# A change to a kernel

A Trainium2 kernel in raw Bass. Each change is traced through the code before it is run; then its result is given, and at the end why.

## The inputs

From the reference program:

~~~python
kernel_name = 'mk_adaln_d1_jaxref_r8_4a8789'
_drawn_inputs = setup_inputs
def setup_inputs(seed: int=0):
    np.random.seed(seed)
    _w = jnp.asarray
    def _L0_attn_setup():
        import jax, jax.numpy as jnp
        import numpy as np
        N_HEAD = 16
        key = jax.random.key(seed)
        k1, k2, k3 = jax.random.split(key, 3)
        B, T, C = (4, 256, 256)
        x = jax.random.normal(k1, (B, T, C), dtype=jnp.float32)
        w_attn = jax.random.normal(k2, (C, 3 * C), dtype=jnp.float32) * (1.0 / np.sqrt(C))
        b_attn = jnp.zeros((3 * C,), dtype=jnp.float32)
        w_proj = jax.random.normal(k3, (C, C), dtype=jnp.float32) * (1.0 / np.sqrt(C))
        b_proj = jnp.zeros((C,), dtype=jnp.float32)
        return {'x': x, 'w_attn': w_attn, 'b_attn': b_attn, 'w_proj': w_proj, 'b_proj': b_proj}
    _L0_attn_in = _L0_attn_setup()
    def _L0_ffn_setup():
        import jax, jax.numpy as jnp
        import numpy as np
        GROUP_SIZE = 64
        def ternary_quant(w_fp32, g=GROUP_SIZE):
            w = w_fp32.astype(jnp.bfloat16)
            w_g = w.reshape(-1, g)
            scale = jnp.clip(jnp.mean(jnp.abs(w_g), axis=-1, keepdims=True), 1e-08, None)
            q = jnp.clip(jnp.round(w_g / scale), -1, 1)
            w_hat = (q * scale).reshape(w.shape)
            return w + jax.lax.stop_gradient(w_hat - w)
        def rms_norm(x):
            eps = jnp.finfo(x.dtype).eps.astype(jnp.float32)
            xf = x.astype(jnp.float32)
            inv = jax.lax.rsqrt(jnp.mean(xf * xf, axis=-1, keepdims=True) + eps)
            return (xf * inv).astype(x.dtype)
        key = jax.random.key(seed)
        k1, k2, k3 = jax.random.split(key, 3)
        B, S, D = (2, 256, 256)
        H = 4 * D
        x = jax.random.normal(k1, (B, S, D), dtype=jnp.float32).astype(jnp.bfloat16)
        w_gate_up = jax.random.normal(k2, (2 * H, D), dtype=jnp.float32) * 0.02
        w_proj = jax.random.normal(k3, (D, H), dtype=jnp.float32) * 0.02
        return {'x': x, 'w_gate_up': w_gate_up, 'w_proj': w_proj}
    _L0_ffn_in = _L0_ffn_setup()
    _L0_c = _w((lambda *s: np.random.randn(*s).astype(np.float32) * 0.05)(4, 256))
    _L0_wmod = _w((lambda *s: np.random.randn(*s).astype(np.float32) * 0.05)(256, 6 * 256) * 256 ** (-0.5))
    _d = {'L0_attn_x': _L0_attn_in['x'], 'L0_attn_w_attn': _L0_attn_in['w_attn'], 'L0_attn_b_attn': _L0_attn_in['b_attn'], 'L0_attn_w_proj': _L0_attn_in['w_proj'], 'L0_attn_b_proj': _L0_attn_in['b_proj'], 'L0_ffn_w_gate_up': _L0_ffn_in['w_gate_up'], 'L0_ffn_w_proj': _L0_ffn_in['w_proj'], 'L0_c': _L0_c, 'L0_wmod': _L0_wmod}
    _x0 = _d['L0_attn_x']
    _d['L0_attn_x'] = jax.random.normal(jax.random.fold_in(jax.random.key(seed), 1), (4, 256, 256), dtype=_x0.dtype)
    del _x0
    return _d
def setup_inputs(seed=0):
    import zlib
    import numpy as np
    out = dict(_drawn_inputs(seed))
    spreads = {'L0_attn_b_attn': (0.0, 0.293), 'L0_attn_b_proj': (0.0, 0.303)}
    factors = {}
    for name, (base, spread) in spreads.items():
        noise = np.random.default_rng([zlib.crc32(name.encode()), seed]).standard_normal(out[name].shape)
        drawn = base * np.exp(spread * noise) if base else spread * noise
        out[name] = jnp.asarray(drawn.astype(out[name].dtype))
    for name, factor in factors.items():
        out[name] = (out[name] * factor).astype(out[name].dtype)
    return out
~~~

## The kernel

This version passes the check below. Parts that the changes do not touch are left out, as marked.

~~~python
from contextlib import ExitStack
import concourse.bass as bass
from concourse import mybir
F32 = mybir.dt.float32
F32R = mybir.dt.float32r
BF16 = mybir.dt.bfloat16
U16 = mybir.dt.uint16
ALU = mybir.AluOpType
ACT = mybir.ActivationFunctionType
AX = mybir.AxisListType
P = 128
BANK = 512
H = 16
# ... lines 14 to 19 left out
NU = H // 2
NRING = 3
NX = 2
QCH = 3
def plan(B, HT):
# ... lines 25 to 50 stand in the diff
        steps += [gu[0], ("pv", i, 1)]
        if ok(i + 2):
            steps.append(("v", i + 2))
        steps.append(gu[1])
        if ok(i + 1):
# ... lines 56 to 62 stand in the diff
    steps += [("gu", B - 1, u) for u in range(HT // 2)] + [("down", B - 1), ("ss", B - 1)]
    return [s for s in steps if s]
def number(steps, kinds):
    return {s: n for n, s in enumerate(s for s in steps if s[0] in kinds)}
def adaln_block(nc, x, w_attn, b_attn, w_proj, b_proj, w_gate_up, w_down, c, wmod, out):
    B, T, C = x.shape
    D = C // H
    CT = C // P
    QB = T // P
    HID = w_down.shape[1]
    HT = HID // P
    GT = 2 * HT
    GU = HT // 2
# ... lines 76 to 78 left out
    KX = KS + SHIFT_PARTS
    NQ = GT * C + CT * HID
    QW = NQ // QCH
# ... lines 82 to 89 stand in the diff
            return ctx.enter_context(nc.sbuf_tensor(name, shape, dt))
        def sem(name):
            return ctx.enter_context(nc.semaphore(name))
        xs = sb("xs", [P, B, QB, C])
        c_sb = sb("c_sb", [B, C])
        wat = sb("wat", [P, CT, 3 * C])
        wpr = sb("wpr", [P, CT, C])
        bqk_rows = sb("bqk_rows", [2, C])
        bqk_by_channel = sb("bqk_by_channel", [2, C])
        bqk = sb("bqk", [P, CT, 2])
        bv = sb("bv", [P, C])
        bpr = sb("bpr", [P, C])
        wguT = sb("wguT", [P, CT, 2 * HID], F32R)
        wdnT = sb("wdnT", [P, HT, C], F32R)
# ... lines 104 to 108 left out
        ident = sb("ident", [P, P])
        ident16 = sb("ident16", [P, P], BF16)
        maskq = sb("maskq", [P, 2, P], BF16)
# ... lines 112 to 118 stand in the diff
        gate = sb("gate", [P, B, 2, C])
        bnst = sb("bnst", [P, QB, 6])
        stat = sb("stat", [P, QB, 2])
# ... lines 122 to 125 left out
        qk32 = sb("qk32", [P, 2 * CT, T])
        qkp = sb("qkp", [P, 3, 2 * CT, T], BF16)
# ... lines 128 to 137 left out
        x1 = [sb(f"x1_{i}", [P, QB, C]) for i in range(2)]
# ... lines 139 to 143 left out
        with ExitStack() as start:
# ... lines 145 to 151 left out
            grow = early("grow", [B, 3, 2 * C])
        probs = sb("probs", [P, NU, UW])
        hb = sb("hb", [P, HT, T])
        hsq = sb("hsq", [P, HT, T])
        hp = sb("hp", [P, 2, HT, T], F32R)
        h2p = sb("h2p", [P, 2, CT, T], F32R)
        qst.append(sb("qst1", [KX, H, T], BF16))
# ... lines 159 to 166 stand in the diff
        const_zero, const_ready, vz_zero, ones_ready = (
            sem(n) for n in ("const_zero", "const_ready", "vz_zero", "ones_ready"))
        ring_full, bank_full = sem("ring_full"), sem("bank_full")
        ring_free = [sem(f"ring_free{i}") for i in range(NRING)]
        bank_free = [sem(f"bank_free{i}") for i in range(NX)]
        csil_ready, grow_ready = sem("csil_ready"), sem("grow_ready")
        wb_ready, wmask_ready, wsign_ready, wmag_ready, what_ready, wq_ready = (
# ... lines 174 to 182 stand in the diff
            sem(n) for n in ("silu_ready", "hhi_ready", "hlo_ready", "sq_ready", "rinv_ready",
                             "out_ready", "out_sent"))
        def ring(*step):
            return U[RING[step] % NRING]
        def bank(*step):
            return X[BANKS[step] % NX]
        def frees(*step):
            if step in RING:
                return ring_free[RING[step] % NRING]
            return bank_free[BANKS[step] % NX]
        def filled(eng, *step):
            if step in RING:
                eng.wait_ge(ring_full, RING[step] + 1)
            else:
                eng.wait_ge(bank_full, BANKS[step] + 1)
        def read(eng, *step):
            if step in RING:
                eng.wait_ge(frees(*step), RING[step] // NRING + 1)
            else:
                eng.wait_ge(frees(*step), BANKS[step] // NX + 1)
# ... lines 203 to 223 stand in the diff
                sp.wait_ge(parts_out, 16 * 3 * (b + 1))
# ... lines 225 to 239 stand in the diff
                for i in range(SHIFT_PARTS):
                    sp.dma_start(qst[b % 2][KS + i:KS + i + 1, :, :], mparts[:, i, :]).then_inc(shift_in, 16)
# ... lines 242 to 250 stand in the diff
                    write_parts(i + 2)
                if i >= 2:
                    send_out(i - 2)
# ... lines 254 to 256 left out
                    send_shift(i + 1)
            for b in range(B - 2, B):
                send_out(b)
# ... lines 260 to 266 stand in the diff
            for m in (ident, ident16):
                nc.gpsimd.affine_select(out=m[:, :], in_=m[:, :], compare_op=ALU.not_equal, fill=1.0, base=0,
                                        pattern=[[-1, P]], channel_multiplier=1).then_inc(const_ready, 1)
            nc.gpsimd.affine_select(out=maskq[:, :, :], in_=maskq[:, :, :], compare_op=ALU.is_ge, fill=MASKED, base=0,
# ... lines 271 to 291 stand in the diff
                pool.wait_ge(pool_step, b + 1)
                for q in range(QB):
                    nc.gpsimd.tensor_tensor(xr[:, q, :], xs[:, b, q, :], gbp[:, :], ALU.add).then_inc(xr_ready, 1)
            def scaled(i):
                mask = wmask[:, i * QW:(i + 1) * QW].rearrange("p (g n) -> p g n", n=GROUP)
                pool.wait_ge(wmask_ready, i + 1)
                nc.gpsimd.tensor_tensor(mask, mask, wscale[:, i * QG:(i + 1) * QG].unsqueeze(2).to_broadcast([P, QG, GROUP]),
                                        ALU.mult).then_inc(wmag_ready, 1)
            def hidden_low(b, u):
                n = GU * b + u
                pool.wait_ge(hhi_ready, n + 1)
                nc.gpsimd.tensor_tensor(hp[:, 1, 2 * u:2 * u + 2, :], hb[:, 2 * u:2 * u + 2, :],
                                        hp[:, 0, 2 * u:2 * u + 2, :].bitcast(F32), ALU.subtract).then_inc(hlo_ready, 1)
            def less_weights(i):
                cols = slice(i * QW, (i + 1) * QW)
                pool.wait_ge(what_ready, i + 1)
                nc.gpsimd.tensor_tensor(wmask[:, cols], wmask[:, cols], wb[:, cols], ALU.subtract)\
                    .then_inc(wmin_ready, 1)
            def square_sum(b, u):
                n = GU * b + u
                pool.wait_ge(sq_ready, n + 1)
                if u >= 2:
                    pool.wait_ge(sum_ready, GU * b + u - 1)
                if u >= 1:
                    nc.gpsimd.tensor_tensor(hsq[:, 0:2, :], hsq[:, 0:2, :], hsq[:, 2 * u:2 * u + 2, :],
                                            ALU.add).then_inc(sum_ready, 1)
                if u == GU - 1:
                    pool.wait_ge(sum_ready, GU * b + u)
                    nc.gpsimd.tensor_tensor(hsq[:, 0, :], hsq[:, 0, :], hsq[:, 1, :], ALU.add).then_inc(sum_ready, 1)
# ... lines 321 to 325 left out
            def rsqrt2(b):
                rsqrt(xn2_var, b + 1, rstd, vareps, rstd2_ready)
# ... lines 328 to 334 left out
            pool.wait_ge(rstd_ready, 2)
            pool.wait_ge(vz_zero, 2)
            nc.gpsimd.memset(kst[1][KS:KX, :, :], 1.0).then_inc(ones_ready, 1)
            pool.wait_ge(ones_ready, 2)
# ... lines 339 to 346 stand in the diff
                    rsqrt1(i + 3)
                residual(i)
                if i == 0:
# ... lines 350 to 383 stand in the diff
                nc.scalar.activation(dst.rearrange("p (d h) -> p d h", h=H), src.rearrange("p (h d) -> p d h", d=D),
                                     ACT.Copy).then_inc(done, 1)
            act.wait_ge(bqk_in, 16)
            by_channel(bqk_by_channel[:, :], bqk_rows[:, :], bqk_ordered)
            act.wait_ge(wqk_in, 16)
# ... lines 389 to 398 left out
            def modulated1(b):
                if b == 0:
                    read(act, "modc", 0)
                else:
                    filled(act, "v", b - 1)
                modulated("trA", b, 2, 0, (hT,))
            def modulated2(b):
# ... lines 406 to 408 left out
                modulated("tr2", b, 6, 4, (h2, h2p[:, 0, :, :]))
            def qk(b):
                filled(act, "qk", b)
# ... lines 412 to 428 stand in the diff
                    filled(act, "pv", b - 1, u // (NU // CT))
                nc.scalar.activation(probs[:, u, :], ring("st", b, u)[:, :, :].rearrange("p a n -> p (a n)")[:, 0:UW],
                                     ACT.Exp, scale=SCALE).then_inc(frees("st", b, u), 1)
# ... lines 432 to 448 left out
            def weight_signs(i):
                cols = slice(i * QW, (i + 1) * QW)
                act.wait_ge(wb_ready, i + 1)
                nc.scalar.activation(wsign[:, cols], wb[:, cols], ACT.Sign).then_inc(wsign_ready, 1)
            def weights(n):
# ... lines 454 to 458 left out
                else:
                    dst = wdnT[:, 2 * (n - 8):2 * (n - 8) + 2, :]
                    src = src.rearrange("p (a n) -> p a n", n=C)
                nc.scalar.activation(dst, src, ACT.Copy).then_inc(frees("wT", n), 1)
            modulated1(0)
            qk(0)
            modulated1(1)
# ... lines 466 to 485 stand in the diff
                        weights(2 * u - 1)
# ... lines 487 to 492 stand in the diff
                        silu(i - 1, u)
                        hidden_high(i - 1, u - 1)
                    hidden_high(i - 1, GU - 1)
# ... lines 496 to 505 left out
        def _(dve):
            steps = [0]
            def link(*instructions):
                for ins in instructions:
# ... lines 510 to 519 stand in the diff
                                            ALU.subtract, ALU.mult).then_inc(done, 1)
            def csil_columns():
                filled(dve, "modT")
                nc.vector.tensor_copy(bqk[:, :, :], bank("modT")[:, CT * B:CT * B + 2 * CT].rearrange("p (t s) -> p t s", s=2))
                nc.vector.tensor_copy(csT[:, :, :], bank("modT")[:, 0:CT * B].rearrange("p (t b) -> p t b", b=B))\
                    .then_inc(frees("modT"), 1)
# ... lines 526 to 531 left out
            def gates():
                filled(dve, "grow")
                raw = bank("grow")[0:B, :]
                sgn, mag, res = grow[:, 0, :], grow[:, 1, :], grow[:, 2, :]
                link(nc.vector.tensor_scalar(sgn, raw, 0.0, 2.0, ALU.is_ge, ALU.mult))
                nc.vector.scalar_tensor_tensor(mag, sgn, -1.0, raw, ALU.add, ALU.mult).then_inc(frees("grow"), 1)
                read(dve, "grow")
                link(nc.vector.tensor_scalar_max(mag, mag, 0.25))
                nc.vector.scalar_tensor_tensor(res, sgn, -1.0, mag, ALU.add, ALU.mult).then_inc(grow_ready, 1)
# ... lines 541 to 551 left out
            def threshold(i):
                mag = wmask[:, i * QW:(i + 1) * QW].rearrange("p (g n) -> p g n", n=GROUP)
                thr = wthr[:, i * QG:(i + 1) * QG]
                nc.vector.tensor_tensor(mag, mag, thr.unsqueeze(2).to_broadcast([P, QG, GROUP]),
                                        ALU.is_gt).then_inc(wmask_ready, 1)
            def signed(i):
                w = wmask[:, i * QW:(i + 1) * QW]
                dve.wait_ge(wsign_ready, i + 1)
                dve.wait_ge(wmag_ready, i + 1)
                nc.vector.tensor_tensor(w, w, wsign[:, i * QW:(i + 1) * QW], ALU.mult).then_inc(what_ready, 1)
            def plus_weights(i):
                w = wmask[:, i * QW:(i + 1) * QW]
                dve.wait_ge(wmin_ready, i + 1)
                nc.vector.tensor_tensor(w, w, wb[:, i * QW:(i + 1) * QW], ALU.add).then_inc(wq_ready, 1)
            def layernorm1(b):
                dve.wait_ge(x_in[b], 16)
                if b >= 1:
# ... lines 569 to 579 stand in the diff
                    filled(dve, "pv", b - 2, CT - 1)
                for kb in range(QB):
                    dst = vz[b % 2][:, kb, :, :].rearrange("p (j a) n -> p j (a n)", a=2)
                    src = bank("v", b)[:, kb * C:(kb + 1) * C].rearrange("p (j a n) -> p j a n", a=2, n=D)
                    bias = bv[:, :].rearrange("p (j a n) -> p j a n", a=2, n=D)
                    for a in range(2):
                        last = nc.vector.tensor_tensor(dst[:, :, 48 * a:48 * a + D], src[:, :, a, :], bias[:, :, a, :],
                                                       ALU.add)
# ... lines 588 to 603 stand in the diff
                    filled(dve, "maxT", b - 1)
                r = ring("m", b, u)
                nc.vector.tensor_reduce(nmax[:, 1, 2 * u:2 * u + 2], r[:, 0, :].rearrange("p (h n) -> p h n", n=T),
                                        axis=AX.X, op=ALU.max, negate=True)
                nc.vector.tensor_reduce(nmax[:, 0, 2 * u:2 * u + 2], r[:, 1, 0:2 * P].rearrange("p (h n) -> p h n", n=P),
                                        axis=AX.X, op=ALU.max, negate=True).then_inc(frees("m", b, u), 1)
            def shifts(b):
# ... lines 611 to 615 left out
                dve.wait_ge(shift_ready, b + 1)
                nc.vector.tensor_tensor(mparts[:, 1, :], m, mparts[:, 0, :], ALU.subtract).then_inc(frees("maxT", b), 1)
            def y(b, t):
                filled(dve, "pv", b, t)
                if b >= 1 and t == 0:
                    filled(dve, "wo", b - 1)
                link(nc.vector.reciprocal(rden[:, :], bank("pv", b, t)[:, T:2 * T]))
                nc.vector.tensor_tensor(yT[:, t, :], bank("pv", b, t)[:, 0:T], rden[:, :], ALU.mult)\
# ... lines 624 to 629 stand in the diff
                last.then_inc(frees("wo", b), 1)
# ... lines 631 to 644 stand in the diff
                    dve.wait_ge(sq_ready, GU * (b - 1) + u + 1)
                    dve.wait_ge(hlo_ready, GU * (b - 1) + u + 1)
                nc.vector.tensor_tensor(hb[:, 2 * u:2 * u + 2, :].rearrange("p a n -> p (a n)"), sg[:, u % 2, :],
                                        ring("gu", b, u)[:, 1, :], ALU.mult).then_inc(frees("gu", b, u), 1)
            def mean_square(b):
                filled(dve, "ss", b)
                nc.vector.tensor_scalar(ms[:, :], bank("ss", b)[:, 0:QB], 1.0 / HID, RMS_EPS, ALU.mult, ALU.add)\
                    .then_inc(frees("ss", b), 1)
            def output(b):
                filled(dve, "down", b)
                dve.wait_ge(rinv_ready, b + 1)
                last = [nc.vector.scalar_tensor_tensor(att[:, q, :], bank("down", b)[:, q * C:(q + 1) * C],
                                                       rinv[:, q:q + 1], gate[:, b, 1, :], ALU.mult, ALU.mult)
                        for q in range(QB)][-1]
                last.then_inc(frees("down", b), 1)
                read(dve, "down", b)
                if b >= 1:
                    dve.wait_ge(out_sent, 16 * b)
                nc.vector.tensor_tensor(ob[:, :, :], att[:, :, :], x1[b % 2][:, :, :], ALU.add).then_inc(out_ready, 1)
# ... lines 664 to 673 left out
            for n in range(3):
                part(1, n)
            values(1)
            for u in range(NU):
                maxima(0, u)
            shifts(0)
            magnitudes(0)
# ... lines 681 to 698 stand in the diff
                        signed(0)
# ... lines 700 to 720 stand in the diff
                    hidden(i - 1, 1)
# ... lines 722 to 748 stand in the diff
                    nc.tensor.transpose(bank("modT")[:, t * B:(t + 1) * B], c_sb[:, t * P:(t + 1) * P], ident[0:B, 0:B])
                for t in range(CT):
                    last = nc.tensor.transpose(bank("modT")[:, CT * B + 2 * t:CT * B + 2 * t + 2], bqk_by_channel[:, t * P:(t + 1) * P],
                                               ident[0:2, 0:2])
                return last
            def mod_columns(n):
# ... lines 755 to 759 left out
                for j in range(2):
                    for t in range(CT):
                        o = bank("modc", n)[:, (CT * j + t) * B:(CT * j + t + 1) * B]
                        for k in range(CT):
                            first = (3 * n + j) * C + t * P
                            last = mm(o, wmod_sb[:, k, first:first + P], csT[:, k, :], start=(k == 0), stop=(k == CT - 1))
                return last
            def gate_rows():
                pe.wait_ge(gates_in, 16)
                for n, j in enumerate((2, 5)):
                    for k in range(CT):
# ... lines 771 to 779 stand in the diff
                    for q in range(QB):
                        last = nc.tensor.transpose(bank(step, b)[:, t * T + q * P:t * T + (q + 1) * P],
                                                   xn[:, q, t * P:(t + 1) * P], ident[:, :])
# ... lines 783 to 793 left out
            def v(b):
                if b == 0:
                    pe.wait_ge(wv_in, 16)
                for q in range(QB):
                    for k in range(CT):
                        last = mm(bank("v", b)[:, q * C:(q + 1) * C], hT[:, k, q * P:(q + 1) * P], wat[:, k, 2 * C:3 * C],
                                  start=(k == 0), stop=(k == CT - 1))
# ... lines 801 to 807 stand in the diff
                mm(r[:, 0, :].rearrange("p (a n) -> p a n", n=T)[:, :, P:T], ident16[:, :], maskq[:, :, :],
                   start=False, stop=True)
                for a in range(2):
# ... lines 811 to 817 left out
                    last = nc.tensor.transpose(bank("maxT", b)[0:H, q * P:(q + 1) * P], nmax[:, q, :], ident[:, :])
# ... lines 819 to 861 left out
            def gate_up(b, u):
# ... lines 863 to 866 left out
                for g in range(2):
                    for i in range(2):
                        col = g * HID + (2 * u + i) * P
                        for n in range(2 * CT):
                            last = mm(ring("gu", b, u)[:, g, i * T:(i + 1) * T], wguT[:, n % CT, col:col + P],
                                      h2p[:, n // CT, n % CT, :], start=(n == 0), stop=(n == 2 * CT - 1))
                return last
            def down(b):
# ... lines 875 to 892 stand in the diff
                    if n < 8:
                        g, t = divmod(n, CT)
                        src = (4 * g + i) * C + t * P
                        pe.wait_ge(wq_ready, 1 if g < 2 else 2)
                    else:
                        src = GT * C + (i % 2) * HID + (2 * (n - 8) + i // 2) * P
                        pe.wait_ge(wq_ready, QCH)
# ... lines 900 to 906 stand in the diff
            for step in STEPS:
                if step in RING:
                    if RING[step] >= NRING:
                        pe.wait_ge(ring_free[RING[step] % NRING], RING[step] // NRING)
                    run[step[0]](*step[1:]).then_inc(ring_full, 1)
# ... lines 912 to 917 left out
def kernel(**inputs):
# ... lines 919 to 924 left out
    for name in INS:
        a = np.ascontiguousarray(inputs[name])
        arrays[f"in_{name}"] = a
        args.append(nc.dram_tensor(f"in_{name}", a.shape, mb.dt.from_np(a.dtype), kind="ExternalInput").ap())
    shape = arrays["in_L0_attn_x"].shape
    args.append(nc.dram_tensor("out_x", shape, mb.dt.float32, kind="ExternalOutput").ap())
# ... lines 931 to 933 left out
~~~

## The check

Each version is built for the chip and then run in the instruction-level simulator with its race detector on. The run must end, and the outputs must be finite and agree with the reference within bounds. A version can fail by a data race, a semaphore race, a deadlock, NaN or inf, wrong values, a read of memory that it has not written, or a refusal by the build. The simulator fills memory that was never written with NaN and refuses most reads of bytes that still belong to an earlier tile.

## Change 1, to the kernel above

~~~diff
--- before.py
+++ after.py
@@ -25,26 +25,21 @@
     ok = lambda b: 0 <= b < B
     steps = [("modT",), ("trA", 0), ("modc", 0), ("qk", 0), ("v", 0), ("trA", 1), ("qk", 1), ("grow",), ("modc", 1),
              ("v", 1)]
-    for u in range(NU):
-        steps.append(("m", 0, u))
-        if u < B:
-            steps.append(("gate", u))
-    steps += [("maxT", 0), ("trA", 2), ("qk", 2)]
+    steps += [("m", 0, u) for u in range(NU)] + [("maxT", 0), ("trA", 2), ("qk", 2)]
     for i in range(B):
-        if i >= 1 and ok(i + 2):
-            steps.append(("trA", i + 2))
+        last = i == B - 1
         for u in range(NU):
             steps.append(("st", i, u))
             if ok(i + 1):
                 steps.append(("m", i + 1, u))
             if u == 0 and i >= 1 and ok(i + 2):
                 steps.append(("qk", i + 2))
-            if u == 1 and ok(i - 1):
-                steps.append(("tr2", i - 1))
             if u == 2 and ok(i - 2):
                 steps += [("down", i - 2), ("ss", i - 2)]
-            if u == 5:
+            if u == 5 - last:
                 steps.append(("pv", i, 0))
+            if u == 1 + 3 * last and ok(i - 1):
+                steps.append(("tr2", i - 1))
             if u in (3, 4) and i == 1:
                 steps += [("wT", 2 * u - 2), ("wT", 2 * u - 1)]
         gu = [("gu", i - 1, u) for u in range(HT // 2)] if i >= 1 else [None] * 4
@@ -56,7 +51,10 @@
             steps.append(("maxT", i + 1))
         if i == 0:
             steps += [("wT", n) for n in range(4)]
-        steps += [("wo", i), gu[2], gu[3]]
+        steps.append(("wo", i))
+        if ok(i + 3):
+            steps.append(("trA", i + 3))
+        steps += [gu[2], gu[3]]
         if i == 1:
             steps += [("wT", n) for n in range(8, 12)]
     steps += [("down", B - 2), ("ss", B - 2), ("tr2", B - 1)]
@@ -82,8 +80,9 @@
     QG = QW // GROUP
     STEPS = plan(B, HT)
     RING = number(STEPS, ("qk", "st", "m", "gu"))
-    BANKS = number(STEPS, ("modT", "modc", "grow", "gate", "trA", "v", "pv", "wo", "down", "ss", "tr2", "maxT", "wT"))
+    BANKS = number(STEPS, ("modT", "modc", "grow", "trA", "v", "pv", "wo", "down", "ss", "tr2", "maxT", "wT"))
     scratch = nc.dram_tensor("qk_parts", (2, 3, 2, C, T), BF16, kind="Internal").ap()
+    gate_scratch = nc.dram_tensor("gates", (B, 2 * C), F32, kind="Internal").ap()
     ctx = ExitStack()
     with ctx:
         def sb(name, shape, dt=F32):
@@ -112,7 +111,6 @@
         maskk = sb("maskk", [P, 2, P], BF16)
         onesz = sb("onesz", [P, 2, 32])
         onescol = sb("onescol", [P, 1])
-        pick = sb("pick", [B, B, P])
         expo = sb("expo", [P, QB])
         csT = sb("csT", [P, CT, B])
         modc = sb("modc", [P, 8, B])
@@ -159,8 +157,9 @@
         U = [ctx.enter_context(nc.psum_tensor(f"U{i}", [P, 2, BANK], F32)) for i in range(NRING)]
         X = [ctx.enter_context(nc.psum_tensor(f"X{i}", [P, BANK], F32)) for i in range(NX)]
         x_in = [sem(f"x_in{b}") for b in range(B)]
-        c_in, wmod_in, bqk_in, wqk_in, wv_in, wpr_in, bias_in = (
-            sem(n) for n in ("c_in", "wmod_in", "bqk_in", "wqk_in", "wv_in", "wpr_in", "bias_in"))
+        c_in, wmod_in, bqk_in, wqk_in, wv_in, wpr_in, bv_in, bpr_in, gates_out, gate_in = (
+            sem(n) for n in ("c_in", "wmod_in", "bqk_in", "wqk_in", "wv_in", "wpr_in", "bv_in", "bpr_in",
+                             "gates_out", "gate_in"))
         bqk_ordered, wqk_ordered = sem("bqk_ordered"), sem("wqk_ordered")
         gates_in = sem("gates_in")
         wraw_in = [sem(f"wraw_in{i}") for i in range(QCH)]
@@ -174,9 +173,10 @@
             sem(n) for n in ("wb_ready", "wmask_ready", "wsign_ready", "wmag_ready", "what_ready", "wq_ready"))
         dve_step, pool_step = sem("dve_step"), sem("pool_step")
         var_ready, rstd_ready, xn_ready = sem("var_ready"), sem("rstd_ready"), sem("xn_ready")
+        stack_in = [sem(f"stack_in{i}") for i in range(2)]
         qkhi_ready, wmin_ready, sum_ready = sem("qkhi_ready"), sem("wmin_ready"), sem("sum_ready")
-        part_ready, parts_out, stack_in, shift_ready, shift_in = (
-            sem(n) for n in ("part_ready", "parts_out", "stack_in", "shift_ready", "shift_in"))
+        part_ready, parts_out, shift_ready, shift_in = (
+            sem(n) for n in ("part_ready", "parts_out", "shift_ready", "shift_in"))
         xn2_var, rstd2_ready, xr_ready, x1_ready, xn2_ready, h2lo_ready = (
             sem(n) for n in ("xn2_var", "rstd2_ready", "xr_ready", "x1_ready", "xn2_ready", "h2lo_ready"))
         silu_ready, hhi_ready, hlo_ready, sq_ready, rinv_ready, out_ready, out_sent = (
@@ -203,21 +203,30 @@
         block = ctx.enter_context(nc.Block())
         @block.sync
         def _(sp):
-            sp.dma_start(xs[:, 0, :, :], x[0].rearrange("(q p) c -> p q c", p=P)).then_inc(x_in[0], 16)
+            def load_x(b):
+                sp.dma_start(xs[:, b, :, :], x[b].rearrange("(q p) c -> p q c", p=P)).then_inc(x_in[b], 16)
+            def load_ternary(i):
+                src = (w_gate_up[i * QW // C * P:(i + 1) * QW // C * P, :] if i < QCH - 1 else w_down)
+                sp.dma_start(wraw[:, i * QW:(i + 1) * QW].rearrange("p (t n) -> p t n", n=C if i < QCH - 1 else HID),
+                             src.rearrange("(t p) n -> p t n", p=P)).then_inc(wraw_in[i], 16)
             wa = w_attn.rearrange("(t p) n -> p t n", p=P)
+            load_x(0)
             sp.dma_start(wqk_raw[:, :, :], wa[:, :, 0:2 * C]).then_inc(wqk_in, 16)
-            sp.dma_start(xs[:, 1, :, :], x[1].rearrange("(q p) c -> p q c", p=P)).then_inc(x_in[1], 16)
+            load_x(1)
             sp.dma_start(wat[:, :, 2 * C:3 * C], wa[:, :, 2 * C:3 * C]).then_inc(wv_in, 16)
-            for b in range(2, B):
-                sp.dma_start(xs[:, b, :, :], x[b].rearrange("(q p) c -> p q c", p=P)).then_inc(x_in[b], 16)
+            sp.dma_start(bv[:, :], b_attn[2 * C:3 * C].unsqueeze(0).to_broadcast([P, C])).then_inc(bv_in, 16)
+            load_x(2)
+            sp.dma_start(wmod_sb[:, :, 2 * C:6 * C],
+                         wmod.rearrange("(t p) n -> p t n", p=P)[:, :, 2 * C:6 * C]).then_inc(gates_in, 16)
+            load_ternary(0)
             def write_parts(b):
                 if b >= 2:
-                    sp.wait_ge(stack_in, 16 * 6 * (b - 1))
+                    sp.wait_ge(stack_in[b % 2], 16 * 6 * (b // 2))
                 for i in range(3):
                     if i == 0:
-                        sp.wait_ge(qkhi_ready, b + 1)
+                        sp.wait_ge(qkhi_ready, 2 * CT * (b + 1))
                     else:
-                        sp.wait_ge(part_ready, 3 * b + 1 + i)
+                        sp.wait_ge(part_ready, 6 * b + 4 + i)
                     sp.dma_start(scratch[b % 2, i].rearrange("s (t p) n -> p (s t) n", p=P),
                                  qkp[:, i, :, :]).then_inc(parts_out, 16)
             def read_parts(b):
@@ -225,15 +234,15 @@
                 if b >= 2:
                     filled(sp, "st", b - 2, NU - 1)
                 if b == 1:
-                    filled(sp, "gate", B - 1)
+                    filled(sp, "modc", 1)
                 row = 0
                 for n, top in ((3, 0), (2, 1), (1, 2)):
                     rows = slice(row, row + n * D)
                     sp.dma_start(qst[b % 2][rows, :, :],
-                                 scratch[b % 2, 0:n, 0].rearrange("i (d h) n -> i d (h n)", h=H)).then_inc(stack_in, 16)
+                                 scratch[b % 2, 0:n, 0].rearrange("i (d h) n -> i d (h n)", h=H)).then_inc(stack_in[b % 2], 16)
                     sp.dma_start(kst[b % 2][rows, :, :],
                                  scratch[b % 2, top:top + 1, 1].rearrange("i (d h) n -> i d (h n)", h=H)
-                                 .to_broadcast([n, D, H * T])).then_inc(stack_in, 16)
+                                 .to_broadcast([n, D, H * T])).then_inc(stack_in[b % 2], 16)
                     row += n * D
             def send_shift(b):
                 read(sp, "maxT", b)
@@ -242,9 +251,20 @@
             def send_out(b):
                 sp.wait_ge(out_ready, b + 1)
                 sp.dma_start(out[b].rearrange("(q p) c -> p q c", p=P), ob[:, :, :]).then_inc(out_sent, 16)
-            for b in range(2):
-                write_parts(b)
-                read_parts(b)
+            write_parts(0)
+            read_parts(0)
+            for i in range(1, QCH):
+                load_ternary(i)
+            load_x(3)
+            sp.wait_ge(grow_ready, 1)
+            sp.dma_start(gate_scratch[:, :], grow[:, 2, :]).then_inc(gates_out, 16)
+            write_parts(1)
+            sp.wait_ge(gates_out, 16)
+            sp.dma_start(gate[:, :, :, :].rearrange("p b a n -> p (b a n)"),
+                         gate_scratch.rearrange("b n -> (b n)").unsqueeze(0).to_broadcast([P, 2 * B * C])).then_inc(gate_in, 16)
+            read_parts(1)
+            sp.dma_start(bpr[:, :], b_proj.unsqueeze(0).to_broadcast([P, C])).then_inc(bpr_in, 16)
+            sp.dma_start(wpr[:, :, :], w_proj.rearrange("(t p) n -> p t n", p=P)).then_inc(wpr_in, 16)
             send_shift(0)
             for i in range(B):
                 if i + 2 < B:
@@ -260,7 +280,7 @@
             sp.wait_ge(out_sent, 16 * B)
         @block.gpsimd
         def _(pool):
-            zeros = (ident, ident16, maskq, maskk, onesz, pick)
+            zeros = (ident, ident16, maskq, maskk, onesz)
             for m in zeros:
                 nc.gpsimd.memset(m[:], 0.0).then_inc(const_zero, 1)
             pool.wait_ge(const_zero, len(zeros))
@@ -271,21 +291,18 @@
                                     pattern=[[0, 2], [-1, P]], channel_multiplier=1).then_inc(const_ready, 1)
             nc.gpsimd.affine_select(out=maskk[:, :, :], in_=maskk[:, :, :], compare_op=ALU.is_ge, fill=MASKED, base=0,
                                     pattern=[[0, 2], [1, P]], channel_multiplier=-1).then_inc(const_ready, 1)
-            nc.gpsimd.affine_select(out=pick[:, :, :], in_=pick[:, :, :], compare_op=ALU.not_equal, fill=1.0, base=0,
-                                    pattern=[[-1, B], [0, P]], channel_multiplier=1).then_inc(const_ready, 1)
             for a in range(2):
                 nc.gpsimd.memset(onesz[:, a, D * a:D * a + D], 1.0).then_inc(const_ready, 1)
             nc.gpsimd.memset(onescol[:, :], 1.0).then_inc(const_ready, 1)
             nc.gpsimd.memset(expo[:, :], -0.5).then_inc(const_ready, 1)
-            pool.wait_ge(const_ready, 9)
+            pool.wait_ge(const_ready, 8)
             def rsqrt(ready, count, out_, in_, done):
                 pool.wait_ge(ready, count)
                 nc.gpsimd.tensor_tensor(out_[:, :], in_[:, :], expo[:, :], ALU.pow).then_inc(done, 1)
             def residual(b):
                 if b == 0:
-                    pool.wait_ge(bias_in, 32)
-                    read(pool, "gate", B - 1)
-                    read(pool, "gate", B - 2)
+                    pool.wait_ge(bpr_in, 16)
+                    pool.wait_ge(gate_in, 16)
                 if b >= 1:
                     pool.wait_ge(x1_ready, b)
                 nc.gpsimd.tensor_tensor(gbp[:, :], gate[:, b, 0, :], bpr[:, :], ALU.mult).then_inc(pool_step, 1)
@@ -339,8 +356,9 @@
             rsqrt1(2)
             scaled(0)
             for i in range(B):
-                if i >= 1:
-                    rsqrt2(i - 1)
+                if i == 1:
+                    scaled(2)
+                    less_weights(1)
                 if i >= 2:
                     inverse_rms(i - 2)
                 if i + 3 < B:
@@ -350,34 +368,26 @@
                     less_weights(0)
                     scaled(1)
                 if i == 1:
-                    less_weights(1)
-                    scaled(2)
                     less_weights(2)
                 if i >= 1:
-                    for u in range(GU):
+                    for u in range(GU // 2):
                         hidden_low(i - 1, u)
                         square_sum(i - 1, u)
-            rsqrt2(B - 1)
+                rsqrt2(i)
+                if i >= 1:
+                    for u in range(GU // 2, GU):
+                        hidden_low(i - 1, u)
+                        square_sum(i - 1, u)
             inverse_rms(B - 2)
-            for u in range(GU):
-                hidden_low(B - 1, u)
+            for u in range(GU - 1):
                 square_sum(B - 1, u)
             inverse_rms(B - 1)
         @block.scalar
         def _(act):
             act.dma_start(c_sb[:, :], c).then_inc(c_in, 16)
             act.dma_start(bqk_rows[:, :], b_attn[0:2 * C].rearrange("(s n) -> s n", s=2)).then_inc(bqk_in, 16)
-            wm = wmod.rearrange("(t p) n -> p t n", p=P)
-            act.dma_start(wmod_sb[:, :, 0:2 * C], wm[:, :, 0:2 * C]).then_inc(wmod_in, 16)
-            act.dma_start(wmod_sb[:, :, 2 * C:6 * C], wm[:, :, 2 * C:6 * C]).then_inc(gates_in, 16)
-            act.dma_start(bv[:, :], b_attn[2 * C:3 * C].unsqueeze(0).to_broadcast([P, C])).then_inc(bias_in, 16)
-            act.dma_start(bpr[:, :], b_proj.unsqueeze(0).to_broadcast([P, C])).then_inc(bias_in, 16)
-            for i in range(QCH):
-                src = (w_gate_up[i * QW // C * P:(i + 1) * QW // C * P, :].rearrange("(t p) n -> p t n", p=P)
-                       if i < QCH - 1 else w_down.rearrange("(t p) n -> p t n", p=P))
-                act.dma_start(wraw[:, i * QW:(i + 1) * QW].rearrange("p (t n) -> p t n", n=C if i < QCH - 1 else HID),
-                              src).then_inc(wraw_in[i], 16)
-            act.dma_start(wpr[:, :, :], w_proj.rearrange("(t p) n -> p t n", p=P)).then_inc(wpr_in, 16)
+            act.dma_start(wmod_sb[:, :, 0:2 * C],
+                          wmod.rearrange("(t p) n -> p t n", p=P)[:, :, 0:2 * C]).then_inc(wmod_in, 16)
             act.wait_ge(c_in, 16)
             nc.scalar.activation(c_sb[:, :], c_sb[:, :], ACT.Silu).then_inc(csil_ready, 1)
             def by_channel(dst, src, done):
@@ -412,17 +422,11 @@
                 if b == 0:
                     read(act, "modT")
                 if b >= 1:
-                    act.wait_ge(part_ready, 3 * b)
+                    act.wait_ge(part_ready, 6 * b)
                     act.wait_ge(parts_out, 16 * 3 * b)
-                for o, done in ((qkp[:, 0, :, :], qkhi_ready), (qk32, frees("qk", b))):
-                    for t in range(2 * CT):
-                        last = nc.scalar.activation(o[:, t, :], ring("qk", b)[:, t // CT, (t % CT) * T:(t % CT + 1) * T],
-                                                    ACT.Identity, bias=bqk[:, t % CT, t // CT:t // CT + 1])
-                    last.then_inc(done, 1)
-            def gates(b):
-                filled(act, "gate", b)
-                nc.scalar.activation(gate[:, b, :, :].rearrange("p a n -> p (a n)"), bank("gate", b)[:, :],
-                                     ACT.Copy).then_inc(frees("gate", b), 1)
+                for t in range(2 * CT):
+                    nc.scalar.activation(qkp[:, 0, t, :], ring("qk", b)[:, t // CT, (t % CT) * T:(t % CT + 1) * T],
+                                         ACT.Identity, bias=bqk[:, t % CT, t // CT:t // CT + 1]).then_inc(qkhi_ready, 1)
             def probabilities(b, u):
                 filled(act, "st", b, u)
                 if b >= 1:
@@ -466,20 +470,17 @@
             qk(1)
             for i in range(QCH):
                 cast_weights(i)
-            for b in range(B):
-                gates(b)
-            for i in range(QCH):
-                weight_signs(i)
+            weight_signs(0)
             modulated1(2)
             qk(2)
+            for i in range(1, QCH):
+                weight_signs(i)
             for i in range(B):
-                if i >= 1 and i + 2 < B:
-                    modulated1(i + 2)
                 for u in range(NU):
                     probabilities(i, u)
                     if u == 0 and i >= 1 and i + 2 < B:
                         qk(i + 2)
-                    if u == 1 and i >= 1:
+                    if u == 1 + 3 * (i == B - 1) and i >= 1:
                         modulated2(i - 1)
                     if u in (3, 4) and i == 1:
                         weights(2 * u - 2)
@@ -487,6 +488,8 @@
                 if i == 0:
                     for n in range(4):
                         weights(n)
+                if i + 3 < B:
+                    modulated1(i + 3)
                 if i >= 1:
                     silu(i - 1, 0)
                     for u in range(1, GU):
@@ -510,10 +513,11 @@
                     ins.then_inc(dve_step, 1)
                 steps[0] += len(instructions)
                 dve.wait_ge(dve_step, steps[0])
-            def layernorm(src, ready, n, rsq, done):
+            def moments(src, ready):
                 link(*[nc.vector.bn_stats(bnst[:, q, :], src[:, q, :]) for q in range(QB)])
                 link(*[nc.vector.bn_aggr(stat[:, q, :], bnst[:, q, :]) for q in range(QB)])
                 nc.vector.tensor_scalar_add(vareps[:, :], stat[:, :, 1], LN_EPS).then_inc(ready, 1)
+            def normalized(src, n, rsq, done):
                 dve.wait_ge(rsq, n)
                 for q in range(QB):
                     nc.vector.tensor_scalar(xn[:, q, :], src[:, q, :], stat[:, q, 0:1], rstd[:, q:q + 1],
@@ -569,11 +573,12 @@
                     filled(dve, "trA", b - 1)
                 if b >= 4:
                     filled(dve, "tr2", b - 4)
-                layernorm(xs[:, b, :, :], var_ready, b + 1, rstd_ready, xn_ready)
+                moments(xs[:, b, :, :], var_ready)
+                normalized(xs[:, b, :, :], b + 1, rstd_ready, xn_ready)
             def values(b):
                 filled(dve, "v", b)
                 if b == 0:
-                    dve.wait_ge(bias_in, 32)
+                    dve.wait_ge(bv_in, 16)
                 if b <= 1:
                     dve.wait_ge(vz_zero, 2)
                 else:
@@ -588,16 +593,21 @@
                 last.then_inc(frees("v", b), 1)
             def part(b, n):
                 if n == 0:
+                    filled(dve, "qk", b)
+                    for t in range(2 * CT):
+                        dve.wait_ge(qkhi_ready, 2 * CT * b + CT * (t // CT + 1))
+                        ins = nc.vector.scalar_tensor_tensor(
+                            qk32[:, t, :], ring("qk", b)[:, t // CT, (t % CT) * T:(t % CT + 1) * T],
+                            bqk[:, t % CT, t // CT:t // CT + 1], qkp[:, 0, t, :], ALU.add, ALU.subtract)
+                        ins.then_inc(part_ready if t < 2 * CT - 1 else frees("qk", b), 1)
+                elif n == 1:
                     read(dve, "qk", b)
-                    dve.wait_ge(qkhi_ready, b + 1)
-                    ins = nc.vector.tensor_tensor(qk32[:, :, :], qk32[:, :, :], qkp[:, 0, :, :], ALU.subtract)
-                elif n == 1:
-                    dve.wait_ge(part_ready, 3 * b + 1)
-                    ins = nc.vector.tensor_copy(qkp[:, 1, :, :], qk32[:, :, :])
+                    dve.wait_ge(part_ready, 6 * b + 3)
+                    nc.vector.tensor_copy(qkp[:, 1, :, :], qk32[:, :, :]).then_inc(part_ready, 2)
                 else:
-                    dve.wait_ge(part_ready, 3 * b + 2)
-                    ins = nc.vector.tensor_tensor(qkp[:, 2, :, :], qk32[:, :, :], qkp[:, 1, :, :], ALU.subtract)
-                ins.then_inc(part_ready, 1)
+                    dve.wait_ge(part_ready, 6 * b + 5)
+                    nc.vector.tensor_tensor(qkp[:, 2, :, :], qk32[:, :, :], qkp[:, 1, :, :], ALU.subtract)\
+                        .then_inc(part_ready, 1)
             def maxima(b, u):
                 filled(dve, "m", b, u)
                 if b >= 1 and u == 0:
@@ -624,6 +634,7 @@
                     .then_inc(frees("pv", b, t), 1)
                 read(dve, "pv", b, t)
             def add_attention(b):
+                dve.wait_ge(gate_in, 16)
                 filled(dve, "wo", b)
                 last = [nc.vector.tensor_tensor(att[:, q, :], bank("wo", b)[:, q * C:(q + 1) * C], gate[:, b, 0, :],
                                                 ALU.mult) for q in range(QB)][-1]
@@ -631,14 +642,20 @@
                 read(dve, "wo", b)
                 dve.wait_ge(xr_ready, QB * (b + 1))
                 nc.vector.tensor_tensor(x1[b % 2][:, :, :], att[:, :, :], xr[:, :, :], ALU.add).then_inc(x1_ready, 1)
-            def layernorm2(b):
+            def moments2(b):
                 dve.wait_ge(x1_ready, b + 1)
+                moments(x1[b % 2], xn2_var)
+            def normalized2(b):
                 filled(dve, "trA", min(b + 3, B - 1))
-                layernorm(x1[b % 2], xn2_var, b + 1, rstd2_ready, xn2_ready)
+                normalized(x1[b % 2], b + 1, rstd2_ready, xn2_ready)
             def h2_low(b):
                 read(dve, "tr2", b)
                 nc.vector.tensor_tensor(h2p[:, 1, :, :], h2[:, :, :], h2p[:, 0, :, :].bitcast(F32), ALU.subtract)\
                     .then_inc(h2lo_ready, 1)
+            def hidden_low(b, u):
+                dve.wait_ge(hhi_ready, GU * b + u + 1)
+                nc.vector.tensor_tensor(hp[:, 1, 2 * u:2 * u + 2, :], hb[:, 2 * u:2 * u + 2, :],
+                                        hp[:, 0, 2 * u:2 * u + 2, :].bitcast(F32), ALU.subtract).then_inc(hlo_ready, 1)
             def hidden(b, u):
                 dve.wait_ge(silu_ready, GU * b + u + 1)
                 if b >= 1:
@@ -681,18 +698,18 @@
             threshold(0)
             for i in range(B):
                 a, m, f, d = i + 2 < B, i + 1 < B, i >= 1, i >= 2
-                if f:
-                    layernorm2(i - 1)
                 for u in range(NU):
                     if m:
                         maxima(i + 1, u)
                     if a and u >= 1 and u <= 3:
                         part(i + 2, u - 1)
-                    if f and u == 3:
-                        h2_low(i - 1)
-                    if d and u == 3:
+                    if u == 4 and d:
                         mean_square(i - 2)
-                        output(i - 2)
+                    if u == 5:
+                        if f:
+                            h2_low(i - 1)
+                        if d:
+                            output(i - 2)
                     if u == 4 and i + 3 < B:
                         layernorm1(i + 3)
                     if i == 0 and u == 4:
@@ -700,21 +717,18 @@
                     if i == 0 and u == 6:
                         magnitudes(1)
                     if i == 1 and u == 0:
-                        signed(1)
-                    if i == 1 and u == 2:
                         plus_weights(1)
+                        signed(2)
                     if u == 6:
                         y(i, 0)
-                if i == 1:
-                    signed(2)
                 if i == 0:
                     plus_weights(0)
-                if f:
-                    hidden(i - 1, 0) if i != 1 else None
-                y(i, 1)
+                    threshold(1)
                 if i == 1:
                     plus_weights(2)
-                    hidden(0, 0)
+                if f:
+                    hidden(i - 1, 0)
+                y(i, 1)
                 if a:
                     values(i + 2)
                 if f:
@@ -722,27 +736,32 @@
                 if m:
                     shifts(i + 1)
                 if i == 0:
-                    threshold(1)
                     magnitudes(2)
                 add_attention(i)
+                moments2(i)
+                if i == 0:
+                    threshold(2)
+                    signed(1)
                 if f:
                     hidden(i - 1, 2)
+                normalized2(i)
+                if f:
                     hidden(i - 1, 3)
-                if i == 0:
-                    threshold(2)
-            layernorm2(B - 1)
             mean_square(B - 2)
             output(B - 2)
             h2_low(B - 1)
             for u in range(GU):
                 hidden(B - 1, u)
+                if u >= 1:
+                    hidden_low(B - 1, u - 1)
+            hidden_low(B - 1, GU - 1)
             mean_square(B - 1)
             output(B - 1)
         @block.tensor
         def _(pe):
             mm = nc.tensor.matmul
             def mod_transposed():
-                pe.wait_ge(const_ready, 9)
+                pe.wait_ge(const_ready, 8)
                 pe.wait_ge(csil_ready, 1)
                 pe.wait_ge(bqk_ordered, 1)
                 for t in range(CT):
@@ -771,9 +790,6 @@
                         last = mm(bank("grow")[0:B, n * C:(n + 1) * C], csT[:, k, :], wmod_sb[:, k, j * C:(j + 1) * C],
                                   start=(k == 0), stop=(k == CT - 1))
                 return last
-            def gate_all(b):
-                pe.wait_ge(grow_ready, 1)
-                return mm(bank("gate", b)[:, :], pick[:, b, :], grow[:, 2, :], start=True, stop=True)
             def transposed(step, b):
                 pe.wait_ge(xn_ready if step == "trA" else xn2_ready, QB * (b + 1))
                 for t in range(CT):
@@ -801,7 +817,7 @@
                 return last
             def scores(b, u):
                 q_, k_, r = qst[b % 2], kst[b % 2], ring("m", b, u)
-                pe.wait_ge(stack_in, 16 * 6 * (b + 1))
+                pe.wait_ge(stack_in[b % 2], 16 * 6 * (b // 2 + 1))
                 for a in range(2):
                     h = 2 * u + a
                     mm(r[:, 0, a * T:(a + 1) * T], q_[0:KS, h, P:T], k_[0:KS, h, :], start=(a == 0), stop=False)
@@ -875,18 +891,23 @@
                 if b == 0:
                     for n in (10, 11):
                         read(pe, "wT", n)
-                for q in range(QB):
-                    for i in range(HT):
-                        if q == 0 and i % 2 == 0:
-                            pe.wait_ge(hlo_ready, GU * b + i // 2 + 1)
+                for i in range(HT):
+                    if i % 2 == 0:
+                        pe.wait_ge(hlo_ready, GU * b + i // 2 + 1)
+                    for q in range(QB):
                         for part in range(2):
                             last = mm(bank("down", b)[:, q * C:(q + 1) * C], hp[:, part, i, q * P:(q + 1) * P],
-                                      wdnT[:, i, :], start=(i == 0 and part == 0), stop=(i == HT - 1 and part == 1))
+                                      wdnT[:, i, :], start=(i == 0 and q == 0 and part == 0),
+                                      stop=(i == HT - 1 and part == 1))
                 return last
             def squares(b):
-                pe.wait_ge(sum_ready, GU * (b + 1))
+                tiles = (0,) if b < B - 1 else (0, 1, HT - 2, HT - 1)
+                pe.wait_ge(sq_ready, GU * (b + 1))
+                pe.wait_ge(sum_ready, GU * (b + 1) if b < B - 1 else GU * b + GU - 2)
                 for q in range(QB):
-                    last = mm(bank("ss", b)[:, q:q + 1], hsq[:, 0, q * P:(q + 1) * P], onescol[:, :], start=True, stop=True)
+                    for i in tiles:
+                        last = mm(bank("ss", b)[:, q:q + 1], hsq[:, i, q * P:(q + 1) * P], onescol[:, :],
+                                  start=(i == 0), stop=(i == tiles[-1]))
                 return last
             def weights(n):
                 for i in range(4):
@@ -900,7 +921,7 @@
                     last = nc.tensor.transpose(bank("wT", n)[:, 0:BANK // 2].bitcast(BF16)[:, i * P:(i + 1) * P],
                                                wmask[:, src:src + P], ident16[:, :])
                 return last
-            run = {"modT": mod_transposed, "modc": mod_columns, "grow": gate_rows, "gate": gate_all,
+            run = {"modT": mod_transposed, "modc": mod_columns, "grow": gate_rows,
                    "trA": lambda b: transposed("trA", b), "tr2": lambda b: transposed("tr2", b), "qk": q_and_k,
                    "v": v, "m": scores, "maxT": maxima, "st": shifted_scores, "pv": weighted_values,
                    "wo": projection, "gu": gate_up, "down": down, "ss": squares, "wT": weights}
~~~

### Trace

1. Inventory, in diff order.
- Plan: `gate` steps go. `trA(i+3)` moves to after `wo`. In the last trip `pv(i,0)` moves to u=4 and `tr2(i-1)` to u=4, appended after that `pv`.
- Numbering: `gate` leaves BANKS; DRAM `gate_scratch` (B, 2C) is added; `pick` goes.
- Semaphores: `bv_in`, `bpr_in`, `gates_out`, `gate_in`, and `stack_in` split by parity.
- SP: loads reordered, gate rows broadcast through DRAM, new counts on `qkhi_ready` and `part_ready`.
- Pool: `const_ready` 8; order of `rsqrt2`, `scaled`, `less_weights` and `hidden_low` changes.
- ACT: `qk` writes only `qkp[:,0]`; `gates` goes; `modulated1` and `modulated2` move.
- DVE: `part(b,0)` reads the ring; layernorm is split into moments and normalized; `h2_low`, `mean_square` and `output` move; `hidden_low` is added for the last batch.
- PE: `scores` waits by parity, `down` loops are exchanged, `squares` sums four tiles for the last batch.

2. Sizes: B=4, CT=2, QB=2, HT=8, GU=4, NU=8, QW=6144/3=2048. For `load_ternary(1)`, 2048//256*128=1024, so rows 1024:2048 give 8 tiles of 256 columns, which is 2048. `w_down` gives 2 tiles of 1024. The shapes agree.

3. Do the `part_ready` counts meet? Per batch, t=0..2 give 3, `tensor_copy` gives 2 and the last part gives 1, so 6. Part 1 waits 6b+3, part 2 waits 6b+5, SP waits 6b+5 and 6b+6, and ACT waits 6b. All are reached, and only DVE increments.

4. Can ACT and DVE collide in a `qk` bank? U is [P,2,512], and half t//CT is one 2 KiB bank. DVE waits `2*CT*b + CT*(t//CT+1)`: 4b+2 before half 0 and 4b+4 before half 1. ACT has left each half by then. The t=3 instruction frees the slot, after ACT's four reads. The Trainium skill treats access to one bank by two engines as a collision, and these waits exclude it here. For `qk32`, the wait on qkhi of batch b passes through ACT's `part_ready >= 6b`, so the prior batch's readers are finished.

5. `stack_in` parity: each read gives 6 DMAs, 96. `scores(b)` waits 96*(b//2+1), and `write_parts(2)` waits 96 on parity 0. b=3 waits 96 on parity 1 before rewriting scratch[1]. All increments of one round are needed, so out-of-order DMA completion does no harm.

6. Gates: SP waits `grow_ready`, writes scratch, waits `gates_out >= 16`, then reads it back. Pool and DVE both wait `gate_in`. The DRAM read after write is closed by the full completion count. Does reuse of `grow`'s early bytes matter? `read_parts(1)` follows the `gates_out` wait on SP. Whether other early buffers, such as the raw weights, lose an ordering with `filled(sp,"gate",B-1)` gone depends on layout lines left out.

7. `down`: only i=0,q=0,part=0 has start. It clears the bits of the bank, and q=1's first matmul then overwrites its own columns. On a chip the values are right. `squares` for b=3 uses tiles 0,1,6,7. Pool's u=1 and u=2 sums fold tiles 2,3 and 4,5 into 0,1, giving `sum_ready` 12+2=14, which equals the wait GU*3+2. `sq_ready` 16 covers tiles 6,7. The column sums are complete.

8. Bank order after the change:
- 0 modT, 1 trA0, 2 modc0, 3 v0, 4 trA1, 5 grow, 6 modc1, 7 v1, 8 maxT0, 9 trA2
- 10 pv00, 11 pv01, 12 v2, 13 maxT1, 14-17 wT, 18 wo0, 19 trA3
- 20 tr2(0), 21-24 wT, 25 pv10, 26 pv11, 27 v3, 28 maxT2, 29 wo1, 30-33 wT
- 34 tr2(1), 35 down0, 36 ss0, 37 pv20, 38 pv21, 39 maxT3, 40 wo2
- 41 down1, 42 ss1, 43 pv30, 44 tr2(2), 45 pv31, 46 wo3

9. Middle trip i=2. DVE at u=4 runs `mean_square(0)`. At u=5 it runs `h2_low(1)`, waiting on tr2(1), bank use 34, which PE issues ahead of down0. Then `output(0)` frees use 35, and pv20 (37) may start. `y(2,0)` follows at u=6. This trip moves.

10. Last trip i=3, last=1. In u=4 the plan runs `if u == 5 - last` first, appending pv(3,0), and only then `if u == 1 + 3 * last`, appending tr2(2). Down1 and ss1 came at u=2. With NX=2, pv30 (43) uses the X bank that down1 (41) used. PE therefore needs `bank_free[1] >= 21`; the uses 1,3,...,41 give exactly 21, the last of them down1's.

11. Who frees down1? Only `last.then_inc(frees("down", b), 1)` in `output(1)` on DVE. At i=3, u=5, DVE runs `h2_low(i - 1)`, that is h2_low(2), and only then `output(i - 2)`. `h2_low(2)` begins with `read(dve, "tr2", 2)`, a wait for `bank_free[0] >= 44//2+1 = 23`. Uses 0..42 give 22, so the 23rd must come from tr2(2).

12. Could tr2(2) be released another way? It is freed once ACT's `modulated2(2)` has read a filled bank, and `filled` needs `bank_full >= 45`, which PE reaches only after pv30 (the 44th) and tr2(2). PE is a single stream and stands at pv30. The cycle is: PE pv30 waits for DVE output(1); DVE stands in h2_low(2) waiting for tr2(2); tr2(2) stands behind pv30 on PE. No timing alters it. The general wait for X banks on PE lies in left-out lines, but its counts are fixed by `read` and by the ring form printed beside it.

13. Does an earlier wait save it? `mean_square(1)` at u=4 frees use 42 only. In the old order tr2 was at u=1, ahead of down, and pv at u=5, so no such cycle existed.

14. Remaining: `hidden_low` on DVE for b=3 gives 4 `hlo_ready`, and Pool skips that batch, so 16 is reached. `const_ready`: 2+2+2+1+1=8.

15. Weighing: the cycle at pv(3,0) is certain on every schedule. The early-buffer overlap of step 6 is only possible and cannot be settled from the printed lines. The forecast is a deadlock in the last trip.

Verdict before the run: it deadlocks (chance of passing: 4 in 100).

### Result

The version deadlocked.

~~~text
DeadlockException: Deadlock detected!
simulate(): machine quiescent with 19 timeline(s) still parked — deadlock:
  core 0 I-103: parked on SemWait { wait: SyncWait { sync_type: semaphore, id: 149, ant_name: Some("part_ready"), wait_mode: sem_ge_imm, wait_value: Some(17), wait_reg: None }, receive_overhead_ns: 0 }
  core 0 I-1337: parked on SemWait { wait: SyncWait { sync_type: semaphore, id: 127, ant_name: Some("ring_free1"), wait_mode: sem_ge_imm, wait_value: Some(4), wait_reg: None }, receive_overhead_ns: 12 }
  core 0 I-190: parked on SemWait { wait: SyncWait { sync_type: semaphore, id: 141, ant_name: Some("var_ready"), wait_mode: sem_ge_imm, wait_value: Some(4), wait_reg: None }, receive_overhead_ns: 35 }
  core 0 I-362: parked on SemWait { wait: SyncWait { sync_type: semaphore, id: 124, ant_name: Some("ring_full"), wait_mode: sem_ge_imm, wait_value: Some(14), wait_reg: None }, receive_overhead_ns: 8 }
[cut]
~~~

## Why change 1 failed

Another version passed the same check. Against the failing version:

~~~diff
--- before.py
+++ after.py
@@ -694,6 +694,7 @@
             for u in range(NU):
                 maxima(0, u)
             shifts(0)
+            part(2, 0)
             magnitudes(0)
             threshold(0)
             for i in range(B):
@@ -701,15 +702,17 @@
                 for u in range(NU):
                     if m:
                         maxima(i + 1, u)
-                    if a and u >= 1 and u <= 3:
+                    if a and u == 1 and i >= 1:
+                        part(i + 2, 0)
+                    if a and u in (2, 3):
                         part(i + 2, u - 1)
                     if u == 4 and d:
                         mean_square(i - 2)
                     if u == 5:
-                        if f:
-                            h2_low(i - 1)
                         if d:
                             output(i - 2)
+                        if f and m:
+                            h2_low(i - 1)
                     if u == 4 and i + 3 < B:
                         layernorm1(i + 3)
                     if i == 0 and u == 4:
@@ -721,6 +724,8 @@
                         signed(2)
                     if u == 6:
                         y(i, 0)
+                if f and not m:
+                    h2_low(i - 1)
                 if i == 0:
                     plus_weights(0)
                     threshold(1)
@@ -898,7 +903,7 @@
                         for part in range(2):
                             last = mm(bank("down", b)[:, q * C:(q + 1) * C], hp[:, part, i, q * P:(q + 1) * P],
                                       wdnT[:, i, :], start=(i == 0 and q == 0 and part == 0),
-                                      stop=(i == HT - 1 and part == 1))
+                                      stop=(i == HT - 1 and q == QB - 1 and part == 1))
                 return last
             def squares(b):
                 tiles = (0,) if b < B - 1 else (0, 1, HT - 2, HT - 1)
~~~

The message shows a ring deadlock in trip i=0. With `RING` numbering, `qk(2)` is 10, `st(0,0)` 11, `m(1,0)` 12, `st(0,1)` 13 and `m(1,1)` 14. Uses 10 and 13 share slot 1, so before `st(0,1)` PE needs `ring_free1` at 13//3=4. Uses 1, 4 and 7 give three; the fourth is `qk(2)`'s.

Change 1 took that release from ACT and gave it to DVE's `part(b, 0)`. For b=2 it runs at u=1, after `maxima(1, 1)`, which waits for `ring_full` 15, behind `st(0,1)` on PE. I-1337 is parked on `ring_free1` >= 4. I-362 waits for `ring_full` 14, ACT's `st(0,1)`. I-103 waits for `part_ready` 17 = 6·2+4+1, SP's.

The added `part(2, 0)` after `shifts(0)` releases slot 1 before any `maxima(1, u)`, and the `i >= 1` guard drops the late call. That cures the cycle. At i=1, `qk(3)` is 29 and its slot's next use is 32, after `m(2,1)` at 31, so u=1 remains early enough.

The deciding rule is in the code: one in-order stream per engine, and `pe.wait_ge(ring_free[RING[step] % NRING], RING[step] // NRING)`. The cycle needs no particular timing, so a chip would hang too (not run).

The trace in hindsight. The outcome was right, the cause wrong: the run stops at `st(0,1)`, long before step 10's `pv(3,0)`. Step 3, "All are reached", is false: `part_ready` never gets to 17, because `part(2, 0)` is never reached. Step 15, "a deadlock in the last trip", is false: it is in trip i=0. For the same reason step 9's "This trip moves" and step 12's "stands at pv30" are false of this version: neither trip i=2 nor `pv(3,0)` is reached. Step 4 saw that DVE now frees the `qk` slot but never placed that release against `maxima(1, 1)`.

The `pv(3,0)` cycle of steps 10 to 12 recounts correctly (21 and 23), but no run shows it. The passing version lacks it: `output` now precedes `h2_low`, which in the last trip comes after the u loop. Step 6's doubt rested on left-out layout lines, and step 10 on a left-out bank wait.

To carry over. When a change moves a ring slot's release to another engine, number the ring uses and check that this engine reaches the release before it waits for any step queued behind the slot's next use, starting with the first trip.
